# A change to a kernel

A Trainium2 kernel in Tile for eight cores. Each change is traced through the code before it is run; then its result is given, and at the end why.

## The inputs

From the reference program:

~~~python
kernel_name = 'mk_macaron_d1_jaxref_r4_55c593'
_drawn_inputs = setup_float32
def setup_float32(seed: int=0):
    np.random.seed(seed)
    _w = jnp.asarray
    def _L0_attn_setup():
        import jax, jax.numpy as jnp
        import numpy as np
        B, L, D = (4, 512, 512)
        E, N, DT, DC = (1024, 16, 128, 4)
        EPS = 1e-05
        key = jax.random.key(0)
        ks = jax.random.split(key, 12)
        s = lambda k, shape, scale: jax.random.normal(k, shape, jnp.float32) * scale
        return {'x': jax.random.normal(ks[0], (B, L, D), jnp.float32), 'norm_w': jnp.ones((D,), jnp.float32), 'W_skip': s(ks[1], (E, D), 0.02), 'W_in': s(ks[2], (E, D), 0.02), 'conv_w': s(ks[3], (E, 1, DC), 0.1), 'conv_b': jnp.zeros((E,), jnp.float32), 'Wd1': s(ks[4], (DT, E), 0.02), 'Wd2': s(ks[5], (E, DT), 0.02), 'bd2': jnp.zeros((E,), jnp.float32), 'WB': s(ks[6], (N, E), 0.02), 'WC': s(ks[7], (N, E), 0.02), 'A_log': s(ks[8], (E, N), 0.5), 'W_D': jnp.ones((E,), jnp.float32), 'W_out': s(ks[9], (D, E), 0.02)}
    _L0_attn_in = _L0_attn_setup()
    def _L0_ffn_setup():
        import jax, jax.numpy as jnp
        import numpy as np
        def _sparsify_2to4(h):
            B, S, I = h.shape
            g = h.reshape(B, S, I // 4, 4)
            a = jnp.abs(g)
            _, idx = jax.lax.top_k(a, 2)
            pos = jnp.arange(4)
            mask = (pos == idx[..., 0:1]) | (pos == idx[..., 1:2])
            return (g * mask.astype(g.dtype)).reshape(B, S, I)
        key = jax.random.key(0)
        k1, k2, k3, k4 = jax.random.split(key, 4)
        B, S, H, I = (4, 512, 512, 2048)
        x = jax.random.normal(k1, (B, S, H), dtype=jnp.float32)
        w_gate = jax.random.normal(k2, (H, I), dtype=jnp.float32) / np.sqrt(H)
        w_up = jax.random.normal(k3, (H, I), dtype=jnp.float32) / np.sqrt(H)
        w_down = jax.random.normal(k4, (I, H), dtype=jnp.float32) / np.sqrt(I)
        return {'x': x, 'w_gate': w_gate, 'w_up': w_up, 'w_down': w_down}
    _L0_ffn_in = _L0_ffn_setup()
    _d = {'L0_attn_x': _L0_attn_in['x'], 'L0_attn_norm_w': _L0_attn_in['norm_w'], 'L0_attn_W_skip': _L0_attn_in['W_skip'], 'L0_attn_W_in': _L0_attn_in['W_in'], 'L0_attn_conv_w': _L0_attn_in['conv_w'], 'L0_attn_conv_b': _L0_attn_in['conv_b'], 'L0_attn_Wd1': _L0_attn_in['Wd1'], 'L0_attn_Wd2': _L0_attn_in['Wd2'], 'L0_attn_bd2': _L0_attn_in['bd2'], 'L0_attn_WB': _L0_attn_in['WB'], 'L0_attn_WC': _L0_attn_in['WC'], 'L0_attn_A_log': _L0_attn_in['A_log'], 'L0_attn_W_D': _L0_attn_in['W_D'], 'L0_attn_W_out': _L0_attn_in['W_out'], 'L0_ffn_w_gate': _L0_ffn_in['w_gate'], 'L0_ffn_w_up': _L0_ffn_in['w_up'], 'L0_ffn_w_down': _L0_ffn_in['w_down']}
    _x0 = _d['L0_attn_x']
    _d['L0_attn_x'] = jax.random.normal(jax.random.fold_in(jax.random.key(0), 1), (8, 512, 512), dtype=_x0.dtype)
    del _x0
    return _d
def setup_float32(seed=0):
    import zlib
    import numpy as np
    out = dict(_drawn_inputs(seed))
    spreads = {'L0_attn_norm_w': (1.0, 0.2),
     'L0_attn_conv_b': (0.0, 0.1),
     'L0_attn_bd2': (0.0, 0.1),
     'L0_attn_W_D': (1.0, 0.2)}
    factors = {}
    for name, (base, spread) in spreads.items():
        noise = np.random.default_rng([zlib.crc32(name.encode()), seed]).standard_normal(out[name].shape)
        drawn = base * np.exp(spread * noise) if base else spread * noise
        out[name] = jnp.asarray(drawn.astype(out[name].dtype))
    for name, factor in factors.items():
        out[name] = (out[name] * factor).astype(out[name].dtype)
    return out
def setup_inputs():
    return {k: jnp.asarray(v).astype(jnp.bfloat16) for k, v in setup_float32(0).items()}
~~~

## The kernel

This version passes the check below.

~~~python
import contextlib
import concourse.bass as bass
import concourse.tile as tile
from concourse import mybir
A = mybir.AluOpType
F = mybir.ActivationFunctionType
BF = mybir.dt.bfloat16
F32 = mybir.dt.float32
F16 = mybir.dt.float16
U16 = mybir.dt.uint16
ENG = mybir.EngineType
P = 128
L, D, I, E, N, DT = 512, 512, 2048, 1024, 16, 128
H = L // 2
ET = E // P
HS = 16.0
EPS = 1e-5
NG = 4
S = H + 2
RESET = 1e25
def input_shard_spec():
    return {"L0_attn_x": (("core_a", "core_b", "hbm"), None, None)}
def kernel(tc, ins, outs):
    nc = tc.nc
    x = ins["L0_attn_x"]
    out = outs[0]
    with (
        tc.sbuf_pool(name="const", bufs=1, reuse_waits="tile") as cp,
        tc.sbuf_pool(name="wts", bufs=1, reuse_waits="tile") as wp,
        tc.sbuf_pool(name="res", bufs=1, reuse_waits="tile") as rp,
        contextlib.ExitStack() as early,
        tc.psum_pool(name="psb", bufs=1) as pp,
        tc.tile_pool(name="scr", bufs=1, space=bass.MemoryType.DRAM) as dp,
        tc.manual_schedule(engines={ENG.PE, ENG.Activation, ENG.DVE, ENG.Pool}),
    ):
        ep0 = early.enter_context(tc.sbuf_pool(name="early0", bufs=1, side="right", reuse_waits="tile"))
        x_sb = ep0.tile([P, 4, D], BF, name="x_sb")
        xr = x[0].rearrange("(m p two) d -> two m p d", two=2, p=P)
        for m in range(4):
            (nc.sync if m < 2 else nc.scalar).dma_start(out=x_sb[:, m, :], in_=xr[m // 2, m % 2])
        negA = cp.tile([P, ET, N], F32, name="negA")
        alog = cp.tile([P, ET, N], BF, name="alog")
        with nc.allow_non_contiguous_dma(reason="small parameter"):
            nc.scalar.dma_start(out=alog[:], in_=ins["L0_attn_A_log"].rearrange("(t p) n -> p t n", p=P))
        tiny = cp.tile([P, 4], F32, name="tiny")
        nc.vector.memset(tiny[:], 0.0)
        nc.scalar.activation(negA[:], alog[:], F.Exp)
        nc.scalar.activation(tiny[:, 1:2], tiny[:, 0:1], F.Silu)
        ident = cp.tile([P, P], BF, name="ident")
        nc.gpsimd.memset(ident[:], 0.0)
        nc.gpsimd.affine_select(
            out=ident[:], in_=ident[:], compare_op=A.not_equal, fill=1.0, base=0,
            pattern=[[-1, P]], channel_multiplier=1,
        )
        mhalf = cp.tile([P, 1], F32, name="mhalf")
        nc.gpsimd.memset(mhalf[:], -0.5)
        ones16 = cp.tile([N, P], BF, name="ones16")
        nc.gpsimd.memset(ones16[:], 1.0)
        warm = cp.tile([P, 512], BF, name="warm")
        nc.vector.memset(warm[:], 0.0)
        wg = [wp.tile([P, 4, 512], BF, name=f"wg{g}") for g in range(4)]
        wu = [wp.tile([P, 4, 512], BF, name=f"wu{g}") for g in range(4)]
        wd = wp.tile([P, 4, 4, D], BF, name="wd")
        wgr = ins["L0_ffn_w_gate"].rearrange("(p k) i -> p k i", k=4)
        wur = ins["L0_ffn_w_up"].rearrange("(p k) i -> p k i", k=4)
        for g in range(4):
            nc.sync.dma_start(out=wg[g][:], in_=wgr[:, :, g * 512 : (g + 1) * 512])
            nc.sync.dma_start(out=wu[g][:], in_=wur[:, :, g * 512 : (g + 1) * 512])
        praw = {}
        def params(name, shape, src):
            raw = cp.tile([P, *shape], BF, name=name + "_r")
            with nc.allow_non_contiguous_dma(reason="small parameter"):
                nc.sync.dma_start(out=raw[:], in_=src)
            t = cp.tile([P, *shape], F32, name=name)
            praw[name] = (t, raw)
            return t
        normw = params("normw", [4], ins["L0_attn_norm_w"].rearrange("(k p) -> p k", p=P))
        convw = params("convw", [ET, 4], ins["L0_attn_conv_w"].rearrange("(t p) o c -> p t (o c)", p=P))
        wD = params("wD", [ET], ins["L0_attn_W_D"].rearrange("(t p) -> p t", p=P))
        convb = params("convb", [ET], ins["L0_attn_conv_b"].rearrange("(t p) -> p t", p=P))
        bd2 = params("bd2", [ET], ins["L0_attn_bd2"].rearrange("(t p) -> p t", p=P))
        wdr = ins["L0_ffn_w_down"].rearrange("(g p k) h -> g p k h", g=4, p=P)
        for g in range(4):
            nc.sync.dma_start(out=wd[:, g, :, :], in_=wdr[g])
        WskT = ep0.tile([P, 4, E], BF, name="WskT")
        xT2 = ep0.tile([P, 4, L], BF, name="xT2")
        ep = early.enter_context(tc.sbuf_pool(name="early", bufs=1, side="right", reuse_waits="tile"))
        WinT = ep.tile([P, 4, E], BF, name="WinT")
        dgc = ep.tile([P, ET, 4, P], BF, name="dgc")
        WoT = wp.tile([P, ET, D], BF, name="WoT")
        Wd1T = wp.tile([P, ET, DT], BF, name="Wd1T")
        Wd2T = wp.tile([P, E], BF, name="Wd2T")
        WBCT = wp.tile([P, ET, 2 * N], BF, name="WBCT")
        dgD = wp.tile([P, ET, P], BF, name="dgD")
        for k in range(4):
            nc.sync.dma_start_transpose(out=WinT[:, k, :], in_=ins["L0_attn_W_in"][:, k * P : (k + 1) * P])
        for k in range(4):
            nc.sync.dma_start_transpose(out=WskT[:, k, :], in_=ins["L0_attn_W_skip"][:, k * P : (k + 1) * P])
        for t in range(ET):
            cs = slice(t * P, (t + 1) * P)
            nc.sync.dma_start_transpose(out=WBCT[:, t, 0:N], in_=ins["L0_attn_WB"][:, cs])
            nc.sync.dma_start_transpose(out=WBCT[:, t, N:], in_=ins["L0_attn_WC"][:, cs])
            nc.sync.dma_start_transpose(out=Wd1T[:, t, :], in_=ins["L0_attn_Wd1"][:, cs])
        nc.sync.dma_start_transpose(out=Wd2T[:], in_=ins["L0_attn_Wd2"][:, :])
        for t in range(ET):
            nc.sync.dma_start_transpose(out=WoT[:, t, :], in_=ins["L0_attn_W_out"][:, t * P : (t + 1) * P])
        x1 = rp.tile([P, 4, D], F32, name="x1")
        PT = {}
        for i in range(2):
            PT[6 + i] = pp.tile([P, 512], F32, name=f"B{i}")
        def wides(pool, pre, n):
            for i in range(n):
                PT[f"w{i}"] = pool.tile([P, 4, H], F32, name=f"{pre}w{i}")
        def banks(pool, pre, ids):
            for i in ids:
                PT[i] = pool.tile([P, 512], F32, name=f"{pre}b{i}")
        def wide(i):
            return PT[f"w{i}"][:]
        def bank(i):
            return PT[i][:]
        def ln_stats(src, sp, m, eps):
            mv = sp.tile([P, 2], F32, name="mv", tag="mv", bufs=4)
            r = sp.tile([P, 1], F32, name="r", tag="r", bufs=4)
            ve = sp.tile([P, 1], F32, name="ve", tag="ve", bufs=4)
            st = sp.tile([P, 6], F32, name="st", tag="st", bufs=4)
            nc.vector.bn_stats(st[:], src[:, m, :])
            nc.vector.bn_aggr(mv[:], st[:])
            nc.vector.tensor_scalar(ve[:], mv[:, 1:2], eps, None, A.add)
            nc.gpsimd.tensor_tensor(r[:], ve[:], mhalf[:], op=A.pow)
            return mv, r
        def ln_apply(src, dst, m, mvr):
            mv, r = mvr
            nc.vector.tensor_scalar(dst[:, m, :], src[:, m, :], mv[:, 0:1], r[:], A.subtract, A.mult)
        def pe_transpose(xln, b, m, strided):
            pt = bank(b).bitcast(BF)[:, 0 : 4 * P].rearrange("p (k c) -> p k c", k=4)
            for k in range(4):
                src = xln[:, m, k::4] if strided else xln[:, m, k * P : (k + 1) * P]
                nc.tensor.transpose(pt[:, k, :], src, ident[:])
            return pt
        def evac(pt, xT, m):
            nc.vector.tensor_copy(xT[:, :, m * P : (m + 1) * P], pt)
        rot = [0]
        def gu_mm(xT, g, c0, w):
            pts = []
            for w_ in (wg, wu):
                i = rot[0] % 3
                rot[0] += 1
                pt = wide(i)[:, :, 0:w]
                for kk in range(4):
                    for k in range(4):
                        nc.tensor.matmul(
                            pt[:, kk, :], w_[g][:, k, kk::4],
                            xT[:, k, c0 : c0 + w], start=k == 0, stop=k == 3,
                        )
                pts.append(pt)
            return pts
        def gu_post(fp, pts, hs, g, c0, w, fast):
            pg, pu = pts
            def tl(name, n, dt):
                return fp.tile([P, n, H], dt, name=name, tag=name, bufs=2)[:, :, 0:w]
            s = tl("s", 4, BF)
            nc.scalar.activation(s, pg, F.Silu)
            uv = tl("uv", 4, F16)
            nc.scalar.activation(uv, pu, F.Copy, scale=1.0 / HS)
            h = tl("h", 4, F16)
            nc.vector.tensor_tensor(h, uv, s, op=A.mult)
            key = tl("key", 4, U16)
            for kk in range(4):
                nc.vector.tensor_scalar(
                    key[:, kk, :], h[:, kk, :].bitcast(U16), 0x7FFC, 3 - kk, A.bitwise_and, A.bitwise_or
                )
            mx = tl("mx", 2, U16)
            mn = tl("mn", 2, U16)
            nc.vector.tensor_tensor(mx, key[:, 0:2, :], key[:, 2:4, :], op=A.max)
            nc.vector.tensor_tensor(mn, key[:, 0:2, :], key[:, 2:4, :], op=A.min)
            ta = tl("ta", 1, U16)
            tb = tl("tb", 1, U16)
            nc.vector.tensor_tensor(ta, mx[:, 0:1, :], mx[:, 1:2, :], op=A.min)
            nc.vector.tensor_tensor(tb, mn[:, 0:1, :], mn[:, 1:2, :], op=A.max)
            nc.vector.tensor_tensor(ta, ta, tb, op=A.max)
            mask = tl("mask", 4, F16)
            nc.vector.tensor_tensor(mask, key, ta.to_broadcast([P, 4, w]), op=A.is_ge)
            (nc.vector if fast else nc.gpsimd).tensor_tensor(hs[g][:, :, c0 : c0 + w], h, mask, op=A.mult)
        def gu(fp, xT, hs, g, c0, w, fast=False):
            gu_post(fp, gu_mm(xT, g, c0, w), hs, g, c0, w, fast)
        def down_mm(hs, m, b, gs):
            po = bank(b)
            for g in gs:
                for kk in range(4):
                    nc.tensor.matmul(
                        po, hs[g][:, kk, m * P : (m + 1) * P], wd[:, g, kk, :],
                        start=g == 0 and kk == 0, stop=g == 3 and kk == 3, skip_group_check=True,
                    )
            return po
        ALL = range(4)
        f1ps = contextlib.ExitStack()
        with tc.sbuf_pool(name="f1", bufs=1, reuse_waits="tile") as fp:
            p6 = f1ps.enter_context(tc.psum_pool(name="psf1", bufs=1, reuse_waits="tile"))
            wides(p6, "f", 3)
            for i in range(14):
                nc.tensor.matmul(bank(6), warm[:, 0:P], warm[:], start=True, stop=True)
            xln = fp.tile([P, 4, D], BF, name="xln")
            xT = fp.tile([P, 4, L], BF, name="xT")
            hs = [fp.tile([P, 4, L], F16, name=f"hs{g}") for g in range(4)]
            for hf in range(2):
                ms = (2 * hf, 2 * hf + 1)
                mvs = [ln_stats(x_sb, fp, m, EPS) for m in ms]
                for m, mvr in zip(ms, mvs):
                    ln_apply(x_sb, xln, m, mvr)
                for m in ms:
                    evac(pe_transpose(xln, 6 + (m + 1) % 2, m, True), xT, m)
            nc.vector.tensor_scalar(negA[:], negA[:], -1.0, -1e-22, A.mult, A.min)
            def mk_dgc(t):
                nc.gpsimd.tensor_tensor(
                    dgc[:, t], ident[:].unsqueeze(1).to_broadcast([P, 4, P]),
                    praw["convw"][1][:, t, :].unsqueeze(2).to_broadcast([P, 4, P]), op=A.mult,
                )
            for g in ALL:
                pts = gu_mm(xT, g, 0, H)
                if g == 2:
                    for t, raw in praw.values():
                        nc.gpsimd.tensor_copy(t[:], raw[:])
                    nc.gpsimd.tensor_scalar(normw[:], normw[:], (1.0 + EPS) ** -0.5, None, A.mult)
                if g >= 2:
                    for t in range(2 * (g - 2), 2 * (g - 1)):
                        mk_dgc(t)
                gu_post(fp, pts, hs, g, 0, H, False)
            for g in ALL:
                pts = gu_mm(xT, g, H, H)
                if g < 3:
                    for t in range(4 + g, 5 + g if g < 2 else 8):
                        mk_dgc(t)
                for W in (WinT, WskT):
                    nc.vector.tensor_scalar(W[:, g, :], W[:, g, :], normw[:, g : g + 1], None, A.mult)
                gu_post(fp, pts, hs, g, H, H, g == 3)
            xln2 = fp.tile([P, 4, D], BF, name="xln2")
            E2 = EPS * EPS / (1.0 + EPS)
            def evac_x1(m, po):
                nc.vector.scalar_tensor_tensor(x1[:, m, :], po, 0.5 * HS, x_sb[:, m, :], A.mult, A.add)
            po = [None] * 4
            po[0] = down_mm(hs, 0, 6, ALL)
            evac_x1(0, po[0])
            mv0 = ln_stats(x1, fp, 0, E2)
            po[1] = down_mm(hs, 1, 7, ALL)
            ln_apply(x1, xln2, 0, mv0)
            evac_x1(1, po[1])
            mv1 = ln_stats(x1, fp, 1, E2)
            f1ps.close()
            p6 = f1ps.enter_context(tc.psum_pool(name="psm1", bufs=1, reuse_waits="tile"))
            banks(p6, "m", range(6))
            def proj(t, cs):
                for k in range(4):
                    nc.tensor.matmul(
                        bank(2 + t % 4)[:, cs], WinT[:, k, t * P : (t + 1) * P], xT2[:, k, cs],
                        start=k == 0, stop=k == 3, skip_group_check=True,
                    )
            po[2] = down_mm(hs, 2, 0, ALL)
            ln_apply(x1, xln2, 1, mv1)
            evac(pe_transpose(xln2, 6, 0, False), xT2, 0)
            evac_x1(2, po[2])
            mv2 = ln_stats(x1, fp, 2, E2)
            evac(pe_transpose(xln2, 7, 1, False), xT2, 1)
            ln_apply(x1, xln2, 2, mv2)
            po[3] = down_mm(hs, 3, 1, ALL)
            evac_x1(3, po[3])
            mv3 = ln_stats(x1, fp, 3, E2)
            evac(pe_transpose(xln2, 6, 2, False), xT2, 2)
            ln_apply(x1, xln2, 3, mv3)
            for t in range(4):
                proj(t, slice(0, 3 * P))
            evac(pe_transpose(xln2, 7, 3, False), xT2, 3)
            for t in range(4):
                proj(t, slice(3 * P, L))
            nc.gpsimd.tensor_tensor(
                dgD[:], ident[:].unsqueeze(1).to_broadcast([P, ET, P]),
                praw["wD"][1][:].unsqueeze(2).to_broadcast([P, ET, P]), op=A.mult,
            )
        with tc.sbuf_pool(name="mam", bufs=1, reuse_waits="tile") as mp:
            u = mp.tile([P, ET, L], BF, name="u")
            gt = mp.tile([P, ET, L], BF, name="gt")
            dgB = mp.tile([P, 2, N, P], BF, name="dgB")
            dgE = mp.tile([P, 2, N // 2, P], BF, name="dgE")
            Bbc = mp.tile([P, N // 2, H], BF, name="Bbc")
            Cbc = mp.tile([P, N, 2, H], BF, name="Cbc")
            cbb = mp.tile([P, H], BF, name="cbb")
            dl = mp.tile([P, ET, 3, S], BF, name="dl")
            du = mp.tile([P, ET, L], BF, name="du")
            bt = mp.tile([P, 4, N], F32, name="bt")
            nc.gpsimd.memset(dl[:, :, 0, H:], 0.0)
            nc.gpsimd.memset(dl[:, :, 2, 1:2], RESET)
            with tc.sbuf_pool(name="m1", bufs=1, reuse_waits="tile") as sp:
                p1 = bank(0)
                pBC = bank(1)[0 : 2 * N, :]
                ups = {}
                def conv(t):
                    up = ups[t]
                    pc = bank(6 + t % 2).rearrange("p (a k) -> p a k", a=2)
                    nc.tensor.matmul(pc, dgc[:, t, 3, :], up[:, :, 2:], start=True, stop=False, skip_group_check=True)
                    taps = [
                        (0, 2, 1, 1), (0, 1, 0, 1), (0, 0, 1, 0),
                        (1, 2, 0, 2), (1, 1, 1, 1), (1, 0, 0, 1),
                    ]
                    for i, (oh, c, ih, off) in enumerate(taps):
                        nc.tensor.matmul(
                            pc[:, oh, :], dgc[:, t, c, :], up[:, ih, off : off + H],
                            start=False, stop=i == len(taps) - 1, skip_group_check=True,
                        )
                    nc.scalar.activation(u[:, t, :], bank(6 + t % 2), F.Silu, bias=convb[:, t : t + 1])
                def acc(t):
                    st, sp_ = t == 0, t == ET - 1
                    nc.tensor.matmul(pBC, WBCT[:, t, :], u[:, t, :], start=st, stop=sp_, skip_group_check=True)
                    nc.tensor.matmul(p1, Wd1T[:, t, :], u[:, t, :], start=st, stop=sp_, skip_group_check=True)
                for t in range(ET + 2):
                    if t < ET:
                        b = 2 + t % 4
                        if t >= 4:
                            proj(t, slice(0, L))
                        up = sp.tile([P, 2, H + 2], BF, name="up", tag="up", bufs=3)
                        ups[t] = up
                        nc.gpsimd.memset(up[:, :, 0:2], 0.0)
                        nc.vector.tensor_copy(up[:, :, 2:], bank(b).rearrange("p (a k) -> p a k", a=2))
                    if 0 <= t - 1 < ET:
                        conv(t - 1)
                    if 0 <= t - 2 < ET:
                        acc(t - 2)
                BC = sp.tile([2 * N, L], BF, name="BC")
                nc.vector.tensor_copy(BC[:], pBC)
                d1 = sp.tile([P, L], BF, name="d1")
                nc.scalar.activation(tiny[:, 2:3], tiny[:, 0:1], F.Softplus)
                nc.scalar.copy(d1[:], p1)
                scr = dp.tile([2 * N, L], BF, name="scr")
                nc.sync.dma_start(out=scr[:], in_=BC[:])
                C2 = sp.tile([N, H], BF, name="C2")
                for n0 in range(0, N, NG):
                    if n0 % (2 * NG) == 0:
                        nc.sync.dma_start(
                            out=Bbc[:, n0 // 2 : n0 // 2 + NG, :],
                            in_=scr[n0 : n0 + NG, 0:H].unsqueeze(0).to_broadcast([P, NG, H]),
                        )
                    if n0 == 0:
                        nc.sync.dma_start(out=C2[:], in_=scr[N:, 0:H])
                    for a_, c0 in ((1, H), (0, 1)):
                        nc.sync.dma_start(
                            out=Cbc[:, n0 : n0 + NG, a_, :],
                            in_=scr[N + n0 : N + n0 + NG, c0 : c0 + H].unsqueeze(0).to_broadcast([P, NG, H]),
                        )
                def skip_mm(i):
                    t, k = i // 4, i % 4
                    nc.tensor.matmul(
                        bank(2 + t % 4), WskT[:, k, t * P : (t + 1) * P], xT2[:, k, :],
                        start=k == 0, stop=k == 3, skip_group_check=True,
                    )
                    if k == 3:
                        nc.vector.tensor_copy(gt[:, t, :], bank(2 + t % 4))
                def delta(t):
                    pd = bank(6 + t % 2)
                    nc.tensor.matmul(pd, Wd2T[:, t * P : (t + 1) * P], d1[:], start=True, stop=True, skip_group_check=True)
                    flat = dl[:, t].rearrange("p a s -> p (a s)")
                    dv = flat[:, 0 : 2 * (S + 1)].rearrange("p (a s) -> p a s", s=S + 1)[:, :, 0:H]
                    nc.scalar.activation(dv, pd.rearrange("p (a k) -> p a k", a=2), F.Softplus, bias=bd2[:, t : t + 1])
                    nc.gpsimd.tensor_tensor(dl[:, t, 2, 2 : H + 1], dl[:, t, 0, 1:H], dl[:, t, 1, 2 : H + 1], op=A.add)
                    nc.vector.tensor_tensor(
                        du[:, t, :].rearrange("p (a k) -> p a k", a=2), dv,
                        u[:, t, :].rearrange("p (a k) -> p a k", a=2), op=A.mult,
                    )
                def mk_dgB(lb, n0):
                    for n in range(n0, n0 + NG):
                        nc.vector.tensor_scalar(dgB[:, lb, n, :], ident[:], bt[:, 2 + lb, n : n + 1], None, A.mult)
                si = 0
                for _ in range(2):
                    skip_mm(si)
                    si += 1
                for t in range(ET):
                    delta(t)
                    if t == 0:
                        ptb = bank(0).bitcast(BF)[:, 0 : 4 * N].rearrange("p (a n) -> p a n", a=4)
                        for lb in range(4):
                            nc.tensor.transpose(ptb[:, lb, :], BC[0:N, lb * P : (lb + 1) * P], ident[0:N, 0:N])
                        nc.vector.tensor_copy(bt[:], ptb)
                        for lb in range(2):
                            mk_dgB(lb, 0)
                    if t >= 1:
                        for _ in range(2):
                            skip_mm(si)
                            si += 1
                cbs = sp.tile([N, H], BF, name="cbs")
                nc.vector.tensor_tensor(cbs[:], BC[0:N, 0:H], C2[:], op=A.mult)
                nc.tensor.matmul(bank(1)[:, 0:H], ones16[:], cbs[:], start=True, stop=True, skip_group_check=True)
                nc.vector.tensor_copy(cbb[:], bank(1)[:, 0:H])
                for c in range(2):
                    for lb in range(2):
                        nc.gpsimd.tensor_tensor(
                            dgE[:, lb, c * NG : (c + 1) * NG, :], ident[:].unsqueeze(1).to_broadcast([P, NG, P]),
                            bt[:, lb, (2 * c + 1) * NG : (2 * c + 2) * NG].unsqueeze(2).to_broadcast([P, NG, P]), op=A.mult,
                        )
                while si < 4 * ET:
                    skip_mm(si)
                    si += 1
                for n0 in range(NG, N, NG):
                    for lb in range(2):
                        mk_dgB(lb, n0)
            f1ps.close()
            early.close()
            with (
                tc.sbuf_pool(name="m3z", bufs=1, side="right", reuse_waits="tile") as zp,
                tc.sbuf_pool(name="m3", bufs=1, side="right", reuse_waits="tile") as sp,
            ):
                pyps = contextlib.ExitStack()
                pyp = pyps.enter_context(tc.psum_pool(name="pspy", bufs=1, reuse_waits="tile"))
                banks(pyp, "y", range(2))
                pbps = contextlib.ExitStack()
                wides(pbps.enter_context(tc.psum_pool(name="pspb", bufs=1, reuse_waits="tile")), "p", 2)
                GPT = N // NG
                G = ET * GPT
                at, bet, qt, pbt_, ht, wt, zt, pyt, dut = {}, {}, {}, {}, {}, {}, {}, {}, {}
                def s_exp(g):
                    t, n0 = g // GPT, (g % GPT) * NG
                    a = at[g] = sp.tile([P, 3, NG, H], F16, name="a", tag="a", bufs=4)
                    for j in range(NG):
                        nc.scalar.activation(a[:, :, j, :], dl[:, t, :, 1 : H + 1], F.Exp, scale=negA[:, t, n0 + j : n0 + j + 1])
                def s_be(g, part):
                    t, n0 = g // GPT, (g % GPT) * NG
                    c = n0 // (2 * NG)
                    if part == 0:
                        bet[g] = sp.tile([P, NG, H], BF, name="be", tag="be", bufs=3)
                    b = bet[g]
                    if n0 % (2 * NG) == 0:
                        if part == 0:
                            nc.gpsimd.tensor_tensor(
                                b[:], Bbc[:, c * NG : (c + 1) * NG, :],
                                du[:, t, 0:H].unsqueeze(1).to_broadcast([P, NG, H]), op=A.mult,
                            )
                        return
                    pe_ = bank(6 + part).rearrange("p (n k) -> p n k", n=2)
                    for lb in range(2):
                        nc.tensor.matmul(
                            pe_[:, :, lb * P : (lb + 1) * P], dut[t][:, lb, :],
                            dgE[:, lb, c * NG + 2 * part : c * NG + 2 * part + 2, :],
                            start=lb == 0, stop=True, skip_group_check=True,
                        )
                    nc.scalar.copy(b[:, 2 * part : 2 * part + 2, :], pe_)
                def s_tr(t):
                    ptr = bank(6).bitcast(BF)[:, 0:L].rearrange("p (a k) -> p a k", a=4)
                    for lb in range(4):
                        nc.tensor.transpose(ptr[:, lb, :], du[:, t, lb * P : (lb + 1) * P], ident[:])
                    dut[t] = sp.tile([P, 4, P], BF, name="duT", tag="duT", bufs=2)
                    nc.vector.tensor_copy(dut[t][:], ptr)
                    v = sp.tile([P, H], BF, name="v", tag="v", bufs=2)
                    nc.vector.tensor_tensor(v[:], du[:, t, 0:H], cbb[:], op=A.mult)
                    py = pyt[t] = bank(t % 2)
                    nc.tensor.matmul(py, dgD[:, t, :], u[:, t, :], start=True, stop=False, skip_group_check=True)
                    nc.tensor.matmul(py[:, 0:H], ident[:], v[:], start=False, stop=False, skip_group_check=True)
                def s_q(g):
                    t, n0 = g // GPT, (g % GPT) * NG
                    q = qt[g] = sp.tile([P, NG, H], BF, name="q", tag="q", bufs=2)
                    nc.vector.tensor_tensor(q[:], at[g][:, 1], bet[g][:], op=A.mult)
                    pb = pbt_[g] = wide(g % 2)
                    for j in range(0, NG, 2):
                        for lb in range(2):
                            nc.tensor.matmul(
                                pb[:, j : j + 2, lb * P : (lb + 1) * P], dut[t][:, 2 + lb, :],
                                dgB[:, lb, n0 + j : n0 + j + 2, :], start=lb == 0, stop=False, skip_group_check=True,
                            )
                    for j in range(0, NG, 2):
                        nc.tensor.matmul(pb[:, j : j + 2, :], ident[:], q[:, j : j + 2, :], start=False, stop=True, skip_group_check=True)
                def s_scan(g):
                    t, n0 = g // GPT, (g % GPT) * NG
                    a = at[g]
                    h = ht[g] = zp.tile([P, NG, H], BF, name="h", tag="hh", bufs=2)
                    nc.vector.tensor_tensor_scan(
                        h[:].rearrange("p n k -> p (n k)"), a[:, 2].rearrange("p n k -> p (n k)"),
                        pbt_[g].rearrange("p n k -> p (n k)"), 0.0, A.mult, A.add,
                    )
                    w = wt[g] = zp.tile([P, NG, H], BF, name="w", tag="w", bufs=2)
                    z = zt[g] = zp.tile([P, NG, 2, H], BF, name="z", tag="z", bufs=4)
                    nc.vector.tensor_tensor(w[:], a[:, 0], h[:], op=A.mult)
                    if g == G - 1:
                        s_ze(g, nc.vector)
                    if not zo_pool(g):
                        s_zo(g, nc.vector)
                def zo_pool(g):
                    return g < G - 2 and g % 4 == (1 if g % 8 < 4 else 3) or g % 8 == 5 and g < G - 2
                def s_zo(g, eng):
                    t, n0 = g // GPT, (g % GPT) * NG
                    eng.tensor_tensor(zt[g][:, :, 1, :], ht[g][:], Cbc[:, n0 : n0 + NG, 1, :], op=A.mult)
                def s_ze(g, eng):
                    t, n0 = g // GPT, (g % GPT) * NG
                    eng.tensor_tensor(zt[g][:, :, 0, :], wt[g][:], Cbc[:, n0 : n0 + NG, 0, :], op=A.mult)
                def s_acc(g):
                    t, n0 = g // GPT, (g % GPT) * NG
                    py, z = pyt[t], zt[g]
                    for j in range(NG):
                        last = n0 + j == N - 1
                        nc.tensor.matmul(py[:, 1:H], ident[:], z[:, j, 0, 0 : H - 1], start=False, stop=False, skip_group_check=True)
                        nc.tensor.matmul(py[:, H:], ident[:], z[:, j, 1, :], start=False, stop=last, skip_group_check=True)
                def s_out(t):
                    for hf in range(2):
                        cs = slice(hf * H, (hf + 1) * H)
                        nc.vector.tensor_tensor(gt[:, t, cs], pyt[t][:, cs], gt[:, t, cs], op=A.mult)
                def outproj(m, ts):
                    for t in ts:
                        nc.tensor.matmul(
                            bank(2 + m), gt[:, t, m * P : (m + 1) * P], WoT[:, t, :],
                            start=t == 0, stop=t == ET - 1, skip_group_check=True,
                        )
                def ok(g):
                    return 0 <= g < G
                for i in range(-4, G + 5):
                    if i == -4:
                        s_tr(0)
                    if ok(i + 2):
                        s_be(i + 2, 0)
                    if ok(i + 3):
                        s_exp(i + 3)
                    if i == 2:
                        nc.scalar.activation(gt[:], gt[:], F.Silu)
                    if ok(i - 1) and i - 1 != G - 1:
                        s_ze(i - 1, nc.gpsimd)
                        if zo_pool(i - 1):
                            s_zo(i - 1, nc.gpsimd)
                    if ok(i + 1):
                        s_q(i + 1)
                    if ok(i + 2):
                        s_be(i + 2, 1)
                    if ok(i):
                        s_scan(i)
                    if ok(i + 4) and i + 4 > 0 and (i + 4) % GPT == 0:
                        s_tr((i + 4) // GPT)
                    if i == G + 2:
                        pbps.close()
                        banks(pyps.enter_context(tc.psum_pool(name="pspo", bufs=1, reuse_waits="tile")), "o", range(2, 6))
                        for m in range(2):
                            outproj(m, range(ET - 1))
                    if ok(i - 3):
                        s_acc(i - 3)
                    if i == G + 2:
                        for m in range(2, 4):
                            outproj(m, range(ET - 1))
                    if ok(i - 4) and (i - 4) % GPT == GPT - 1:
                        s_out((i - 4) // GPT)
                for m in range(4):
                    outproj(m, [ET - 1])
        with (
            tc.sbuf_pool(name="gath", bufs=1, reuse_waits="tile") as gp,
            tc.sbuf_pool(name="f2", bufs=1, reuse_waits="tile") as fp,
        ):
            mine = gp.tile([P, 4, D], BF, name="mine")
            every = [gp.tile([P, 8, D], BF, name=f"every{m}") for m in range(4)]
            xln = fp.tile([P, 4, D], BF, name="xlnb")
            xT = fp.tile([P, 4, L], BF, name="xTb")
            hs = [fp.tile([P, 4, L], F16, name=f"hsb{g}") for g in range(4)]
            mvs = {}
            for m in range(4):
                nc.vector.tensor_tensor(x1[:, m, :], bank(2 + m), x1[:, m, :], op=A.add)
                mvs[m] = ln_stats(x1, fp, m, EPS)
                if m % 2:
                    for q_ in (m - 1, m):
                        ln_apply(x1, xln, q_, mvs[q_])
                        evac(pe_transpose(xln, 6 + q_ % 2, q_, True), xT, q_)
            pyps.close()
            f2ps = contextlib.ExitStack()
            wides(f2ps.enter_context(tc.psum_pool(name="psf2", bufs=1, reuse_waits="tile")), "g", 3)
            rot[0] = 0
            with tc.collective(replica_groups=[list(range(8))], shared_outs=[e[:] for e in every], sems=4) as cc:
                orr = out.rearrange("r (m p two) d -> two m p r d", two=2, p=P)
                def finish(m, po):
                    nc.vector.scalar_tensor_tensor(mine[:, m, :], po, 0.5 * HS, x1[:, m, :], A.mult, A.add)
                    inc = cc.remote_dma_broadcast_einops(every[m][:], mine[:, m, :], remote_sem=cc.sems[m], repeat="R p f -> S p R f")
                    cc.wait_inc(cc.sems[m], inc, acquire=[every[m][:]])
                    nc.sync.dma_start(out=orr[m // 2, m % 2], in_=every[m][:])
                for g in ALL:
                    gu(fp, xT, hs, g, 0, H)
                for g in ALL:
                    gu(fp, xT, hs, g, H, P, fast=True)
                    if g >= 2:
                        finish(g - 2, down_mm(hs, g - 2, 6 + g % 2, ALL))
                for g in ALL:
                    gu(fp, xT, hs, g, H + P, P, fast=True)
                    if g == 2:
                        po = down_mm(hs, 2, 6, ALL)
                    if g == 3:
                        finish(2, po)
                down_mm(hs, 3, 7, range(3))
                finish(3, down_mm(hs, 3, 7, [3]))
            f2ps.close()
~~~

## The check

Each version is built for the chip and then run in the instruction-level simulator with its race detector on. The run must end, and the outputs must be finite and agree with the reference within bounds. A version can fail by a data race, a semaphore race, a deadlock, NaN or inf, wrong values, a read of memory that it has not written, or a refusal by the build. The simulator fills memory that was never written with NaN and refuses most reads of bytes that still belong to an earlier tile. Tile gives a tile its slot at its first write; tiles of one tag take their slots in the order in which the code first writes them, while other ready work may be reordered; a deadlock over slots is found when the kernel is built.

## Change 1, to the kernel above

~~~diff
--- before.py
+++ after.py
@@ -88,9 +88,9 @@
         WinT = ep.tile([P, 4, E], BF, name="WinT")
         dgc = ep.tile([P, ET, 4, P], BF, name="dgc")
         WoT = wp.tile([P, ET, D], BF, name="WoT")
-        Wd1T = wp.tile([P, ET, DT], BF, name="Wd1T")
-        Wd2T = wp.tile([P, E], BF, name="Wd2T")
-        WBCT = wp.tile([P, ET, 2 * N], BF, name="WBCT")
+        Wd1T = ep.tile([P, ET, DT], BF, name="Wd1T")
+        Wd2T = ep.tile([P, E], BF, name="Wd2T")
+        WBCT = ep.tile([P, ET, 2 * N], BF, name="WBCT")
         dgD = wp.tile([P, ET, P], BF, name="dgD")
         for k in range(4):
             nc.sync.dma_start_transpose(out=WinT[:, k, :], in_=ins["L0_attn_W_in"][:, k * P : (k + 1) * P])
@@ -412,7 +412,7 @@
                 wides(pbps.enter_context(tc.psum_pool(name="pspb", bufs=1, reuse_waits="tile")), "p", 2)
                 GPT = N // NG
                 G = ET * GPT
-                at, bet, qt, pbt_, ht, wt, zt, pyt, dut = {}, {}, {}, {}, {}, {}, {}, {}, {}
+                at, bet, qt, pbt_, ht, wt, zt, pyt, dut, vt, tht = ({} for _ in range(11))
                 def s_exp(g):
                     t, n0 = g // GPT, (g % GPT) * NG
                     a = at[g] = sp.tile([P, 3, NG, H], F16, name="a", tag="a", bufs=4)
@@ -422,7 +422,7 @@
                     t, n0 = g // GPT, (g % GPT) * NG
                     c = n0 // (2 * NG)
                     if part == 0:
-                        bet[g] = sp.tile([P, NG, H], BF, name="be", tag="be", bufs=3)
+                        bet[g] = sp.tile([P, NG, H], BF, name="be", tag="be", bufs=4)
                     b = bet[g]
                     if n0 % (2 * NG) == 0:
                         if part == 0:
@@ -447,9 +447,11 @@
                     nc.vector.tensor_copy(dut[t][:], ptr)
                     v = sp.tile([P, H], BF, name="v", tag="v", bufs=2)
                     nc.vector.tensor_tensor(v[:], du[:, t, 0:H], cbb[:], op=A.mult)
+                    vt[t] = v
+                def s_py(t):
                     py = pyt[t] = bank(t % 2)
                     nc.tensor.matmul(py, dgD[:, t, :], u[:, t, :], start=True, stop=False, skip_group_check=True)
-                    nc.tensor.matmul(py[:, 0:H], ident[:], v[:], start=False, stop=False, skip_group_check=True)
+                    nc.tensor.matmul(py[:, 0:H], ident[:], vt[t][:], start=False, stop=False, skip_group_check=True)
                 def s_q(g):
                     t, n0 = g // GPT, (g % GPT) * NG
                     q = qt[g] = sp.tile([P, NG, H], BF, name="q", tag="q", bufs=2)
@@ -472,7 +474,7 @@
                         pbt_[g].rearrange("p n k -> p (n k)"), 0.0, A.mult, A.add,
                     )
                     w = wt[g] = zp.tile([P, NG, H], BF, name="w", tag="w", bufs=2)
-                    z = zt[g] = zp.tile([P, NG, 2, H], BF, name="z", tag="z", bufs=4)
+                    z = zt[g] = zp.tile([P, NG, 2, H], BF, name="z", tag="z", bufs=5)
                     nc.vector.tensor_tensor(w[:], a[:, 0], h[:], op=A.mult)
                     if g == G - 1:
                         s_ze(g, nc.vector)
@@ -493,10 +495,15 @@
                         last = n0 + j == N - 1
                         nc.tensor.matmul(py[:, 1:H], ident[:], z[:, j, 0, 0 : H - 1], start=False, stop=False, skip_group_check=True)
                         nc.tensor.matmul(py[:, H:], ident[:], z[:, j, 1, :], start=False, stop=last, skip_group_check=True)
+                def s_tanh(t):
+                    th = tht[t] = sp.tile([P, L], BF, name="th", tag="th", bufs=2)
+                    nc.scalar.activation(th[:], gt[:, t, :], F.Tanh, scale=0.5)
                 def s_out(t):
                     for hf in range(2):
                         cs = slice(hf * H, (hf + 1) * H)
-                        nc.vector.tensor_tensor(gt[:, t, cs], pyt[t][:, cs], gt[:, t, cs], op=A.mult)
+                        th = tht[t][:, cs]
+                        nc.vector.scalar_tensor_tensor(th, th, 1.0, pyt[t][:, cs], A.add, A.mult)
+                        nc.vector.tensor_tensor(gt[:, t, cs], th, gt[:, t, cs], op=A.mult)
                 def outproj(m, ts):
                     for t in ts:
                         nc.tensor.matmul(
@@ -505,39 +512,41 @@
                         )
                 def ok(g):
                     return 0 <= g < G
-                for i in range(-4, G + 5):
+                LAG = 4
+                for i in range(-4, G + LAG + 2):
                     if i == -4:
                         s_tr(0)
-                    if ok(i + 2):
-                        s_be(i + 2, 0)
                     if ok(i + 3):
+                        s_be(i + 3, 0)
                         s_exp(i + 3)
-                    if i == 2:
-                        nc.scalar.activation(gt[:], gt[:], F.Silu)
                     if ok(i - 1) and i - 1 != G - 1:
                         s_ze(i - 1, nc.gpsimd)
                         if zo_pool(i - 1):
                             s_zo(i - 1, nc.gpsimd)
                     if ok(i + 1):
                         s_q(i + 1)
-                    if ok(i + 2):
-                        s_be(i + 2, 1)
+                    if ok(i + 3):
+                        s_be(i + 3, 1)
                     if ok(i):
                         s_scan(i)
+                        if i % GPT == GPT - 2:
+                            s_tanh(i // GPT)
                     if ok(i + 4) and i + 4 > 0 and (i + 4) % GPT == 0:
                         s_tr((i + 4) // GPT)
-                    if i == G + 2:
+                    if i == G + LAG - 1:
                         pbps.close()
                         banks(pyps.enter_context(tc.psum_pool(name="pspo", bufs=1, reuse_waits="tile")), "o", range(2, 6))
                         for m in range(2):
                             outproj(m, range(ET - 1))
-                    if ok(i - 3):
-                        s_acc(i - 3)
-                    if i == G + 2:
+                    if ok(i - LAG):
+                        if (i - LAG) % GPT == 0:
+                            s_py((i - LAG) // GPT)
+                        s_acc(i - LAG)
+                    if i == G + LAG - 1:
                         for m in range(2, 4):
                             outproj(m, range(ET - 1))
-                    if ok(i - 4) and (i - 4) % GPT == GPT - 1:
-                        s_out((i - 4) // GPT)
+                    if ok(i - LAG - 1) and (i - LAG - 1) % GPT == GPT - 1:
+                        s_out((i - LAG - 1) // GPT)
                 for m in range(4):
                     outproj(m, [ET - 1])
         with (
@@ -551,7 +560,7 @@
             hs = [fp.tile([P, 4, L], F16, name=f"hsb{g}") for g in range(4)]
             mvs = {}
             for m in range(4):
-                nc.vector.tensor_tensor(x1[:, m, :], bank(2 + m), x1[:, m, :], op=A.add)
+                nc.vector.scalar_tensor_tensor(x1[:, m, :], bank(2 + m), 0.5, x1[:, m, :], A.mult, A.add)
                 mvs[m] = ln_stats(x1, fp, m, EPS)
                 if m % 2:
                     for q_ in (m - 1, m):
~~~

### Trace

1. The hunks, in order.
- Hunk 1: `Wd1T`, `Wd2T`, `WBCT` move from pool `wts` to pool `early`, which `early.close()` ends.
- Hunk 2: dictionaries `vt`, `tht` are added.
- Hunk 3: tag `be` goes from 3 to 4 slots.
- Hunk 4: the two matmuls that open `py = bank(t % 2)` leave `s_tr` for `s_py`; `v` is kept in `vt[t]`.
- Hunk 5: tag `z` goes from 4 to 5 slots.
- Hunk 6: `s_tanh` writes `th` (tag `th`, 2 slots, [128, 512] bf16); `s_out` gains a `scalar_tensor_tensor` on `th` and PSUM `pyt[t]`.
- Hunk 7: `LAG = 4`; `s_be` runs at i+3, `s_acc` at i-4, `s_out` at i-5; the `Silu` over `gt` goes; pool `pspo` opens at i = 35.
- Hunk 8: `bank(2 + m)` is scaled by 0.5 before the add into `x1`.

2. Hunk 1, lifetime. Is a moved weight read after `early.close()`? `WBCT` and `Wd1T` are read only in `acc(t)`, `Wd2T` only in `delta(t)`. Both are called inside pool `m1`, which ends above `early.close()`. No later line names them.

3. Hunk 1, space before the scan. 2048 + 2048 + 512 = 4608 B move from one side to the other and are live over the same stretch, so the total there stands.

4. Space in the scan phase, bytes per partition. `const`: about 2800. `wts`: `wg`, `wu`, `wd` 49152, `WoT` 8192, `dgD` 2048, sum 59392. `res`: 8192. `mam`: `u`, `gt`, `du` 24576, `dgB` 8192, `dgE` 4096, `Bbc` 4096, `Cbc` 16384, `cbb` 512, `dl` 8·3·258·2 = 12384, `bt` 256, sum 70496. `m3z`: `hh` 4096, `w` 4096, `z` 5·4096 = 20480, sum 28672. `m3`: `a` 4·6144 = 24576, `be` 8192, `duT` 2048, `v` 1024, `q` 4096, `th` 2048, sum 41984. Total about 211540 B. The Trainium skill, "SBUF — State Buffer", gives about 208 KiB usable. Growth over the passing version is 4096 + 2048 + 2048 − 4608 = 3584 B, and about 1300 B remain. It fits, narrowly; `const` rests on 32-byte padding.

5. Tag `be`, 4 slots. `bet[g]` is first written at i = g−3 and last read by `s_q(g)` at i = g−1. At trip i, `be(i+3)` is written while `be(i+1)` and `be(i+2)` are live: three tiles. For odd g the first write is part 1 only in this version. That needs a closer look.

6. `s_be` calls. The loop calls `s_be(i + 3, 0)` and later `s_be(i + 3, 1)`. For odd g (n0 = 4 or 12) the test `n0 % (2 * NG) == 0` fails, so part 0 does run its matmuls into `bank(6)` and copies `b[:, 0:2]`, and part 1 uses `bank(7)` and `b[:, 2:4]`. Step 5 is corrected: part 0 makes the first write, and all four rows get written. The count of three live tiles stands.

7. `dut[t]` ahead of the earlier `s_be`. `s_tr(t)` runs at i = 4t−4. `s_be(4t)` at i = 4t−3 reads `du` and `Bbc` only. `s_be(4t+1)` at i = 4t−2 reads `dut[t]`, two trips after the write; for t = 0 that is i = −4 then −2. Last read of `dut[t]` is `s_q(4t+3)` at 4t+2. Its slot is reused by `dut[t+2]` at 4t+4. Two slots cover it.

8. Tag `v`, 2 slots, now held longer. `v(t)` is written at i = 4t−4; `s_py(t)` reads it at i = 4t+4. `v(t+2)` is written by `s_tr(t+2)` at i = 4t+4, and in that trip `s_tr` stands above `s_py`. First case: i = 4, `s_tr(2)` then `s_py(0)`. So VectorE's `tensor_tensor(v[:], ...)` for t = 2 waits for the slot of `v(0)`, freed by a matmul written later. Is that a cycle?

9. Queues at i = 4. VectorE: `q(5)`, scan(4), `w`, `s_zo`, copy `dut[2]`, then `v(2)`. TensorE: `s_be(7,0)`, `s_q(5)`, `s_be(7,1)`, four transposes of `s_tr(2)`, then `s_py(0)`, then `s_acc(0)`. The transposes need `bank(6)`, freed by ScalarE's copy in `s_be(7,0)`, and `du`. `s_py(0)` needs `dgD`, `u`, `v(0)` and `bank(0)`; `s_acc(0)` follows it. None depends on `v(2)` or on VectorE work behind it. TensorE reaches `s_py(0)`, the slot frees, VectorE goes on.

10. The same at middle and last trips. At i = 12, `s_tr(4)` waits on `s_py(2)`, which overwrites `bank(0)` and needs `s_out(0)`, issued at i = 8, ahead of `v(4)` on VectorE. At i = 24, `v(7)` waits on `s_py(5)`, needing `s_out(3)` from i = 20. No cycle forms. How the builder treats a release written after the next tile's first write is not in the printed lines; by the stated rule of slots it is a wait that can be met.

11. Banks of `py`. `s_py(t)` at 4t+4 opens with `start=True` over all 512 columns, just above `s_acc(4t)`. `s_acc(4t+3)` runs at 4t+7, `s_out(t)` at 4t+8. In trip 4t+8 `s_py(t+1)` writes the other bank. The Trainium skill, "PSUM — Partial Sum Buffer", says the first matmul clears written-bits of its own bank only, so the finished sum of tile t is untouched and each group has one opening.

12. Tag `z`, 5 slots. `z(g)` is first written at i = g or g+1 and read at g+4. `z(g+5)` comes at g+5 at the earliest, after `s_acc(g)` in code order. Enough.

13. Tag `th`. `s_tanh(t)` at i = 4t+2 writes all 512 columns from `gt[:, t, :]`, filled earlier by `skip_mm`. `s_out(t)` reads it at 4t+8; `th(t+2)` is written at 4t+10. For t = 7: i = 30 and i = 36, within `range(-4, 38)`. `s_out` overwrites `gt[:, t]` only after reading `th`, which depends on the tanh.

14. Operands of `s_out`. `scalar_tensor_tensor(th, th, 1.0, pyt[t][:, cs], ...)` has one PSUM input, read by VectorE, and an exact in-place SBUF output. Both inputs of the multiply start at partition 0. Hunk 8 likewise has one PSUM input and a float32 SBUF output.

15. Values. silu(x) = x·σ(x) = 0.5·x·(1 + tanh(x/2)). The new `gt` is (tanh(x/2) + 1)·py·x, twice the old one, for every t. The out-projection is linear, and hunk 8 applies the 0.5. Extra bf16 roundings of `th` add error near 2⁻⁹ each; relative loss is larger only where σ is tiny and the term small.

16. Tail. At i = 35 `pbps.close()` follows the last scan (i = 31). `outproj(m, range(7))` needs `s_out(6)`, issued at i = 32. `s_acc(31)` runs at 35, `s_out(7)` at 36, and `outproj(m, [7])` after the loop closes each group.

17. Forecast. No fault is certain. The riskiest new access is the write of `v(t+2)` into the slot of `v(t)`; it is closed by `s_py((i - LAG) // GPT)`, whose inputs all come from earlier trips. Second is the spare SBUF of about 1300 B. A pass is expected, with a slot deadlock at build and then lack of space as the remaining risks.

Verdict before the run: it passes the check (chance of passing: 70 in 100).

### Result

The version passed the check.

## Why change 1 passed

A near version deadlocked:

~~~text
concourse.bass_interp.DeadlockException: Deadlock detected!
Tile th_1490 (needed by I-1491, InstActivation from kernel.py::500) is waiting for a slot of tag 'th' (without tag= or offset=, a tile's tag is its name) of pool 'm3' (bufs=1); all of that tag's slots are held by th_1364.
If the tiles on a line above must be live at the same time, raise bufs= for their tag or give some of them another tag.
Core 0, ins I-1503, InstActivation from kernel.py::420 deadlocked waiting for instruction I-1491, InstActivation from kernel.py::500 to start in instruction I-1503
[cut]
~~~

From that version to this one:

~~~diff
--- before.py
+++ after.py
@@ -497,5 +497,5 @@
                         nc.tensor.matmul(py[:, H:], ident[:], z[:, j, 1, :], start=False, stop=last, skip_group_check=True)
                 def s_tanh(t):
-                    th = tht[t] = sp.tile([P, L], BF, name="th", tag="th", bufs=1)
+                    th = tht[t] = sp.tile([P, L], BF, name="th", tag="th", bufs=2)
                     nc.scalar.activation(th[:], gt[:, t, :], F.Tanh, scale=0.5)
                 def s_out(t):
~~~

The slot count that the near version tests is that of tag `th`. `s_tanh(t)` writes it at trip 4t+2, under `if i % GPT == GPT - 2:`. `s_out(t)` last reads it at trip 4t+8, from `i - LAG - 1 = 4t+3`. The next tile is written at 4t+6, so two are live together; the one after that comes at 4t+10, once the first is free. `bufs=2` on the `th` line covers exactly that.

The near version had `bufs=1`. Its message shows `th_1490`, written by activation I-1491, waiting for the one slot held by `th_1364`, likely tiles 1 and 0. It also shows activation I-1503, likely an `s_exp` of trip 7, waiting for I-1491 to start.

The rule has two parts. The message shows that a first write waits for a free slot of its tag. The kernel stands under `tc.manual_schedule(engines={ENG.PE, ENG.Activation, ENG.DVE, ENG.Pool})`, so each of these engines issues its instructions in the order written, and one that waits holds up those written after it.

The message is cut, so the rest of the cycle is read from the code. `s_out(0)` at trip 8 frees the slot, but on VectorE it stands behind the `tensor_copy` into `dut[3]` in `s_tr(3)` of the same trip. That copy needs the transposes into `bank(6)`, and they wait for the `nc.scalar.copy` of `s_be(11, 0)` to read that bank. On ScalarE that copy stands behind `s_tanh(1)` of trip 6, which is waiting for the slot.

On a chip. No chip run of this version is shown, and a pass in the simulator leaves that open.

The trace in hindsight. Step 13 decided it: the write at 4t+2, the last read at 4t+8 and the reuse at 4t+10 recount correctly. Step 17 ranked `v` as riskiest, yet the run that deadlocked turned on `th`.

Step 12 holds in "first written at i = g or g+1": `s_scan(g)` calls `tile()` at g, and for `zo_pool` groups both writes come at g+1; its count of five slots stands. Step 5 is false in "For odd g the first write is part 1 only": part 0 writes `b[:, 0:2]` first, as step 6 corrects.

Step 10 left open how the builder treats a release written after the next tile's first write; the pass settles that for `v`. Step 4's total of about 211540 B rested on a guessed padding for `const`; the build accepted the space.

To carry over. When a change adds a tagged tile to a lagged loop, write down the trip of its first write and of its last read, and check that `bufs` covers that tile and the tiles of its tag written in between. Here the span was six trips at one tile per four trips, which needs two slots.
